# A change to a kernel

A Trainium2 kernel in Tile. Each change is traced through the code before it is run; then its result is given, and at the end why.

## The inputs

From the reference program:

~~~python
kernel_name = 'mk_gnn_preln_d2_gnn_r8_8c6726'
~~~

The reference program's inputs, by name, type and shape:

~~~text
x: float32 [6250, 128]
src: int32 [106250]
dst: int32 [106250]
L0_gnn_W: float32 [128, 128]
L0_gnn_b: float32 [128]
L1_gnn_Wq: float32 [128, 128]
L1_gnn_bq: float32 [128]
L1_gnn_Wk: float32 [128, 128]
L1_gnn_bk: float32 [128]
L1_gnn_Wv: float32 [128, 128]
L1_gnn_bv: float32 [128]
L1_gnn_gamma: float32 [128]
L1_gnn_beta: float32 [128]
~~~

## The kernel

This version passes the check below. Parts that the changes do not touch are left out, as marked.

~~~python
from contextlib import ExitStack
import concourse.bass as bass
import concourse.tile as tile
from concourse import mybir
from concourse._compat import with_exitstack
F32 = mybir.dt.float32
F16 = mybir.dt.float16
BF16 = mybir.dt.bfloat16
I32 = mybir.dt.int32
U16 = mybir.dt.uint16
U32 = mybir.dt.uint32
AF = mybir.ActivationFunctionType
OP = mybir.AluOpType
AX = mybir.AxisListType
PSUM = bass.MemoryType.PSUM
DRAM = bass.MemoryType.DRAM
DVE = mybir.EngineType.DVE
PE = mybir.EngineType.PE
P = 128
D = 128
H = 8
HD = D // H
W = D + H
G0 = 4
WIN = 64
PB = 15
CELLS = -(-PB // 2)
# ... lines 28 to 34 stand in the diff
PC = 16
CN = 5
CW = -(-P // CN)
CQ = 4
CR = 8
CL = 8
RUN = 128
SEG = 4
ENDS = 24
def groups(n, size):
    return [(i, min(size, n - i)) for i in range(0, n, size)]
class Kernel:
    def __init__(self, ctx, tc, x, srcp, dstp, srct, dstt, bases, firsts, wins, w0, b0, wq, bq, wk, bk, wv, bv,
                 gamma, beta, out, E):
        self.ctx, self.tc, self.nc = ctx, tc, tc.nc
        self.x, self.srcp, self.dstp, self.srct, self.dstt = x, srcp, dstp, srct, dstt
        self.bases, self.firsts, self.wins = bases, firsts, wins
        self.w0, self.b0, self.gamma, self.beta, self.out, self.E = w0, b0, gamma, beta, out, E
        self.qkv = ((wq, bq), (wk, bk), (wv, bv))
        self.N = x.shape[0]
        self.NB = -(-self.N // P)
        self.NP = self.NB * P
# ... lines 57 to 62 left out
        self.NT1 = self.NB * J
        assert self.N <= 8192 and self.EC <= 1024 and self.ER <= 1024 and self.ER % SEG == 0
        assert PB < self.NB <= 49 and BANK0 * self.NB <= 512 and (J - BANK0) * self.NB <= 512
# ... lines 66 to 73 left out
    def setup(self, early):
        self.early = early
        nc, tc, ctx, NB, N = self.nc, self.tc, self.ctx, self.NB, self.N
# ... lines 77 to 90 left out
        self.hp = hp = self.first_c.enter_context(tc.tile_pool(name="head", bufs=1))
        self.xs = xs = hp.tile([P, NB, D], F32, name="xs")
        nc.gpsimd.memset(xs[:, NB - 1, :], 0.0)
        for c, n in groups(NB - 1, 8):
# ... lines 95 to 108 left out
        for i, (w_, b_) in enumerate(self.qkv):
# ... lines 110 to 113 left out
        self.ident = const.tile([P, P], F32, name="ident")
        nc.vector.tensor_scalar(self.ident, diff, 0.0, None, op0=OP.is_equal)
        self.before = const.tile([P, P], F16, name="before")
        nc.vector.tensor_scalar(self.before, diff, 0.0, None, op0=OP.is_gt)
# ... lines 118 to 131 left out
        identb = self.identb = const.tile([P, P], BF16, name="identb")
        nc.scalar.copy(identb, self.ident)
        pid_i = hp.tile([P, 2], I32, name="pid_i")
        nc.gpsimd.iota(pid_i, pattern=[[P, 2]], base=0, channel_multiplier=1)
        self.pid = const.tile([P, 2], F32, name="pid")
        nc.scalar.copy(self.pid, pid_i)
# ... lines 138 to 142 left out
        nc.scalar.copy(self.slot_f, slot_f[:, :P])
        self.slot16 = const.tile([P, NS], F16, name="slot16")
        nc.scalar.copy(self.slot16, slot_f)
        self.lanes = self.nodes.tile([P, P, PT], F16, name="lanes")
        nc.scalar.copy(self.lanes, self.slot_f[:, :P, None].to_broadcast([P, P, PT]))
# ... lines 148 to 160 left out
    def transposed(self, pool, ps, h, n, room):
        nc = self.nc
        pt = ps.tile([P, 512], F32, name="ps_a")
        for j in range(n):
            nc.tensor.transpose(pt[:, j * P:(j + 1) * P], h[:, j, :], self.ident)
        hT = pool.tile([P, room, P], F32, name="hT")
        nc.scalar.copy(hT.rearrange("p a b -> p (a b)")[:, :n * P], pt[:, :n * P])
        return hT
    def head(self):
        nc, tc, const, NB, NP, N, ER = self.nc, self.tc, self.const, self.NB, self.NP, self.N, self.ER
# ... lines 171 to 175 left out
        self.gtab = self.dram.tile([NP, D], F32, name="gtab")
        gtab_v = self.gtab.rearrange("(b p) f -> p b f", p=P)
        self.end = self.nodes.tile([P, ER], F16, name="end", tag="end")
        with self.first_c:
            hp = self.hp
            hw = self.first_c.enter_context(tc.tile_pool(name="headw", bufs=2))
            ps = self.first_c.enter_context(tc.tile_pool(name="headps", bufs=2, space=PSUM))
            bad = self.bad
            lanes = hp.tile([P, P, BT], F16, name="lanes0")
            nc.scalar.copy(lanes, self.slot_f[:, :P, None].to_broadcast([P, P, BT]))
# ... lines 186 to 188 left out
            for g, n in groups(NB, 8):
# ... lines 190 to 198 left out
            nc.scalar.copy(df, d_i)
# ... lines 200 to 237 left out
            nc.vector.tensor_tensor(isf, isf, prev[:, :, None].to_broadcast([P, SEG, ENDS]), op=OP.mult)
# ... lines 239 to 257 left out
            for t0 in range(0, NE, HC):
                hi = hw.tile([P, NB, HC], F16, name="hi")
                nc.vector.tensor_tensor(hi, lanes[:, :NB, :HC],
                                        nblk[:, None, t0:t0 + HC].to_broadcast([P, NB, HC]), op=OP.is_equal)
                nc.vector.tensor_tensor(hi, hi, deg16[:, None, t0:t0 + HC].to_broadcast([P, NB, HC]), op=OP.mult)
                lo = hw.tile([P, P, HC], F16, name="lo")
                nc.vector.tensor_tensor(lo, lanes[:, :, :HC],
                                        nlane[:, None, t0:t0 + HC].to_broadcast([P, P, HC]), op=OP.is_equal)
# ... lines 266 to 273 left out
            for g, n in groups(NB, 4):
# ... lines 275 to 279 left out
                pw = ps.tile([P, 512], F32, name="ps_w")
                for j in range(n):
                    nc.tensor.matmul(pw[:, j * D:(j + 1) * D], hT[:, j, :], self.w0_sb, start=True, stop=True)
                nc.scalar.copy(xw[:, g:g + n, :].rearrange("p a b -> p (a b)"), pw[:, :n * D])
            for g, n in groups(NB, 7):
                nc.vector.tensor_tensor(xw[:, g:g + n, :], xw[:, g:g + n, :],
                                        self.dinv[:, g:g + n, None].to_broadcast([P, n, D]), op=OP.mult)
                nc.sync.dma_start(gtab_v[:, g:g + n, :], xw[:, g:g + n, :])
            self.starts(hp, ps, degs)
            for g, n in groups(NB, 7):
                nc.scalar.copy(self.xwp[:, g:g + n, 0, :], xw[:, g:g + n, :])
                nc.vector.tensor_sub(xw[:, g:g + n, :], xw[:, g:g + n, :], self.xwp[:, g:g + n, 0, :])
                nc.scalar.copy(self.xwp[:, g:g + n, 1, :], xw[:, g:g + n, :])
# ... lines 293 to 301 left out
            nc.vector.tensor_reduce(bad[:, 4:5], span, axis=AX.X, op=OP.add)
            self.wT = const.tile([P, 3, D], F32, name="wT")
            pt = ps.tile([P, 512], F32, name="ps_a")
            for i in range(3):
                nc.tensor.transpose(pt[:, i * D:(i + 1) * D], self.wqkv_n[:, i, :], self.ident)
            nc.scalar.activation(self.wT[:, 0, :], pt[:, :D], AF.Copy, scale=HD ** -0.5)
            nc.scalar.copy(self.wT[:, 1:, :].rearrange("p a b -> p (a b)"), pt[:, D:3 * D])
            nc.vector.tensor_scalar(self.bqkv_r[:, 0, :], self.bqkv_r[:, 0, :], HD ** -0.5, None, op0=OP.mult)
            left = hp.tile([P, 3 * D], F32, name="left")
            nc.vector.tensor_copy(left, self.bqkv_r.rearrange("p a b -> p (a b)"))
            self.biasp = const.tile([P, 3 * D], BF16, name="biasp")
            nc.vector.memset(self.biasp, 0.0)
            for i in range(3):
                part = hp.tile([P, 3 * D], BF16, name="bias_part")
                nc.vector.tensor_copy(part, left)
                nc.vector.tensor_sub(left, left, part)
                mask = hp.tile([P, 1], F32, name="mask")
                nc.vector.tensor_scalar(mask, self.pid[:, 0:1], float(i), None, op0=OP.is_equal)
                nc.vector.scalar_tensor_tensor(self.biasp, part, mask, self.biasp, op0=OP.mult, op1=OP.add)
    def starts(self, hp, ps, degs):
        nc, NB, n = self.nc, self.NB, PC + 1
# ... lines 323 to 337 left out
        nc.tensor.transpose(pt[:n, :P], at, self.ident)
# ... lines 339 to 341 left out
        self.offs = self.dram.tile([2, n, P], I32, name="offs")
# ... lines 343 to 356 left out
        nc.vector.tensor_copy(self.win_node, w[:, 2, :])
        room = hp.tile([P, self.NW], F32, name="room")
        nc.vector.scalar_tensor_tensor(room, self.win_row, -float(CR), w[:, 1, :], op0=OP.mult, op1=OP.add)
        nc.vector.tensor_scalar(room[:CQ * CW], room[:CQ * CW], float(P), None, op0=OP.is_gt, op1=OP.add,
                                accum_out=self.bad[:CQ * CW, 6:7])
    def gather(self, to, table, idx, t):
        self.nc.gpsimd.indirect_dma_start(
            out=to, out_offset=None, in_=table,
            in_offset=bass.IndirectOffsetOnAxis(ap=idx[:, t:t + 1], axis=0))
    def layer0(self):
        nc, tc, NB, NP, N, E, EC, ER, ET = self.nc, self.tc, self.NB, self.NP, self.N, self.E, self.EC, self.ER, self.ET
        const, dram = self.const, self.dram
        self.idx1 = idx1 = const.tile([P, NB, J], I32, name="idx1")
        self.kvptab = dram.tile([PB * P, 6 * D], BF16, name="kvptab")
        kvptab_v = self.kvptab.rearrange("(b p) f -> p b f", p=P)
        self.kvtab = kvtab = dram.tile([NP, 2 * D], F32, name="kvtab")
        kvtab_v = kvtab.rearrange("(b p) f -> p b f", p=P)
        self.htab = htab = dram.tile([NP, D], F32, name="htab")
# ... lines 375 to 380 stand in the diff
        self.drow = drow = dram.tile([-(-NB * CELLS // P) * P, P], BF16, name="drow")
        gtab_v = self.gtab.rearrange("(b p) f -> p b f", p=P)
        with ExitStack() as l0c:
            l0k = l0c.enter_context(tc.tile_pool(name="l0k", bufs=1))
            l0 = l0c.enter_context(tc.tile_pool(name="l0", bufs=2))
            fin = l0c.enter_context(tc.tile_pool(name="fin", bufs=3))
            finps = l0c.enter_context(tc.tile_pool(name="finps", bufs=2, space=PSUM))
            l0ps = l0c.enter_context(tc.tile_pool(name="l0ps", bufs=2, space=PSUM))
            perm = l0c.enter_context(tc.tile_pool(name="perm", bufs=1, space=PSUM))
            cbps = l0c.enter_context(tc.tile_pool(name="cbps", bufs=2, space=PSUM))
            held = []
            def free():
                return len(held) < 2 or not held[-2]
            def bank():
                assert free()
                held.append(True)
                return finps.tile([P, 512], F32, name="ps_f"), len(held) - 1
            def let_go(i):
# ... lines 399 to 408 left out
            nc.vector.tensor_tensor(loc0, dt_i[:, GA:, :],
                                    base_r[:, GA:, None].to_broadcast([P, self.NG0 - GA, G0]), op=OP.subtract)
            to_i = l0k.tile([1, self.NG0 + 1], I32, name="to_i")
            nc.vector.tensor_scalar(to_i, base_i, float(NODE0), -float(NODE0), op0=OP.max, op1=OP.add)
            acc = l0k.tile([P, NP - NODE0 + WIN], F32, name="acc")
            for c, n in groups(NP - NODE0 + WIN, 1024):
                nc.scalar.activation(acc[:, c:c + n], self.onef.to_broadcast([P, n]), AF.Copy, scale=0.0)
            pp = perm.tile([P, 2, 512], F32, name="pp")
            lower = pp.rearrange("p a b -> p (a b)")
            def big(name, dt, tag, n):
                return l0k.tile([P, max(ER, LT, NB * J)], dt, name=name, tag=tag)[:, :n]
# ... lines 420 to 437 left out
            def ti(n=None):
                return l0.tile([P, max(ER, NB * J)], I32, name="ti", bufs=3)[:, :n or ER]
# ... lines 440 to 446 left out
            def keys():
                s_i, d_i = self.rows["src"][:, :ER], self.rows["dst"][:, :ER]
                own = l0.tile([P, ER], F16, name="own16", tag="h16", bufs=2)
                nc.vector.tensor_tensor(own, d_i, s_i, op=OP.is_equal)
                nc.vector.scalar_tensor_tensor(own, own, 1.0, self.end, op0=OP.mult, op1=OP.mult,
# ... lines 452 to 464 left out
                nc.vector.tensor_tensor(past, past, own, op=OP.add)
# ... lines 466 to 471 left out
                nc.vector.scalar_tensor_tensor(pair16, own, 64.0, t, op0=OP.mult, op1=OP.add)
# ... lines 473 to 497 left out
            def positions():
# ... lines 499 to 506 left out
                for j in range(RT):
                    nc.tensor.transpose(lower[:, j * P:(j + 1) * P], pos[:, j * P:(j + 1) * P], self.ident)
# ... lines 509 to 535 left out
                for h, n in ((0, BANK0), (1, J - BANK0)):
                    nc.tensor.matmul(pp[:, h, :n * NB], zero16, self.slot16[:, :n * NB], start=True, stop=False,
                                     skip_group_check=True)
            def window(t):
# ... lines 540 to 547 left out
                hi = CELLS + min(int(most + 4.5 * most ** 0.5) // P, FAR - 1)
                if d0 < PB * P:
                    return max(int(d0), 0) // (2 * P), hi
                return CELLS + max(int(least - 4.5 * least ** 0.5), 0) // P, hi
            placed = []
            CELLS_IN = max(hi + 1 - lo for lo, hi in map(window, range(EC)))
            def lanes(t0, n):
                r["ol"] = l0.tile([P, 2, P, PT], F16, name="ol", bufs=2)
                nc.vector.tensor_tensor(r["ol"][:, 0, :, :n], self.lanes[:, :, :n],
                                        r["lane"][:, None, t0:t0 + n].to_broadcast([P, P, n]), op=OP.is_equal)
                nc.vector.tensor_tensor(r["ol"][:, 1, :, :n], r["ol"][:, 0, :, :n],
                                        r["b"][:, None, t0:t0 + n].to_broadcast([P, P, n]), op=OP.mult)
            def place(t):
# ... lines 561 to 565 left out
                oh = l0.tile([P, CELLS_IN * NB], F16, name="oh_tau", bufs=LAG + 4)
                nc.vector.tensor_scalar(oh[:, :(hi + 1 - lo) * NB], self.slot16[:, lo * NB:(hi + 1) * NB],
                                        r["code"][:, t:t + 1], None, op0=OP.is_equal)
                placed.append((t, lo, hi, oh, r["ol"], ola))
                if len(placed) > LAG:
                    put()
            def put():
                t, lo, hi, oh, ol, ola = placed.pop(0)
                for o in (ol[:, 1, :, t % PT], ola):
                    for h, f0, f1 in ((0, 0, BANK0), (1, BANK0, J)):
                        x0, x1 = max(lo, f0), min(hi + 1, f1)
                        if x0 < x1:
                            nc.tensor.matmul(pp[:, h, (x0 - f0) * NB:(x1 - f0) * NB], o,
                                             oh[:, (x0 - lo) * NB:(x1 - lo) * NB], start=False, stop=t == EC - 1,
                                             skip_group_check=True)
            def rows_of(table, what, c, m):
                pt, k = bank()
                nc.tensor.transpose(pt[:m, :P], what[:, c:c + m], self.ident)
                lt = fin.tile([P, P], BF16, name="lt", bufs=4)
                nc.scalar.copy(lt[:m, :], pt[:m, :P])
                let_go(k)
                nc.sync.dma_start(table[c:c + m, :], lt[:m, :])
            def unpack():
                vi = big("vi", I32, "big0", NB * J).rearrange("p (a b) -> p a b", b=J)
                for h, f0, f1 in ((0, 0, BANK0), (1, BANK0, J)):
                    v = pp[:, h, :(f1 - f0) * NB].rearrange("p (j b) -> p b j", b=NB)
                    nc.vector.tensor_scalar(vi[:, :, f0:f1], v, 1024.0, None, op0=OP.mult)
                bv = big("bv", F32, "big1", NB * J).rearrange("p (a b) -> p a b", b=J)
                nc.vector.tensor_scalar(bv, vi, 0.0, None, op0=OP.is_gt, op1=OP.add, accum_out=self.bad[:, 5:6])
                ai = ti(NB * J).rearrange("p (a b) -> p a b", b=J)
# ... lines 596 to 601 left out
                loc = big("loc", F32, "big2", NB * J).rearrange("p (a b) -> p a b", b=J)
                nc.vector.tensor_scalar(loc, ai, -1.0, None, op0=OP.add)
                r["loc"] = loc.rearrange("p a b -> p (a b)")
                r["rel"] = bv.rearrange("p a b -> p (a b)")[:, :NB * CELLS]
                rel = r["rel"].rearrange("p (a b) -> p a b", b=CELLS)
                nc.vector.scalar_tensor_tensor(rel, self.slot_f[:, None, :CELLS].to_broadcast([P, NB, CELLS]),
                                               -2.0 * P, idx1[:, :, :CELLS], op0=OP.mult, op1=OP.add)
            def flags():
# ... lines 610 to 619 left out
                nc.vector.tensor_reduce(fails[:, 0:1], sums, axis=AX.X, op=OP.add)
# ... lines 621 to 634 left out
                nc.vector.tensor_reduce(fails[:, 2:3], late, axis=AX.X, op=OP.add)
                total = l0k.tile([1, 1], F32, name="total")
                nc.vector.tensor_reduce(total, fails, axis=AX.X, op=OP.add)
                nc.vector.tensor_scalar(self.flag, total, 0.0, None, op0=OP.is_equal)
            wins = {}
            def fetch_windows(q):
                rows = l0.tile([P, 2, P], I32, name="win", bufs=2)
                m = CQ * CW
                nc.gpsimd.indirect_dma_start(
                    out=rows[:m].rearrange("p a b -> p (a b)"), out_offset=None, in_=self.wins,
                    in_offset=bass.IndirectOffsetOnAxis(ap=self.win_row[:m, q:q + 1], axis=0))
# ... lines 646 to 654 left out
                for i in range(2):
                    nc.tensor.transpose(pt[:, i * P:i * P + m], val[:m, i, :], self.ident[:m, :m])
                code = l0.tile([P, P], F32, name="win_code", bufs=2)
                nc.scalar.copy(code[:, :m], pt[:, :m])
                lane = l0.tile([P, P], F16, name="win_lane", bufs=2)
                nc.scalar.copy(lane[:, :m], pt[:, P:P + m])
# ... lines 661 to 663 left out
            def count_pair(b, j):
# ... lines 665 to 667 left out
                oh = l0.tile([P, 2, 256], F16, name="win_oh", bufs=4)
                ols = []
                for h in range(2):
                    w = w0 + h
                    if w % PT == 0:
                        n = min(PT, m - w)
                        wins["ol"] = l0.tile([P, P, PT], F16, name="win_ol", bufs=2)
                        nc.vector.tensor_tensor(wins["ol"][:, :, :n], self.lanes[:, :, :n],
                                                lane[:, None, w:w + n].to_broadcast([P, P, n]), op=OP.is_equal)
                    nc.vector.tensor_scalar(oh[:, h, :CN * NB], self.slot16[:, :CN * NB], code[:, w:w + 1], None,
                                            op0=OP.is_equal)
                    ols.append(wins["ol"][:, :, w % PT])
                counted.append((j, oh, ols))
                if len(counted) > 2:
                    put_counts()
            def put_counts():
                j, oh, ols = counted.pop(0)
                cb = cbps.tile([P, 512], F32, name="cb")
                for h in range(2):
                    nc.tensor.matmul(cb[:, h * CN * NB:(h + 1) * CN * NB], ols[h], oh[:, h, :CN * NB], start=True,
                                     stop=True)
                c0 = 2 * j * CN
                nc.scalar.copy(self.counts[:, c0:c0 + 2 * CN, :].rearrange("p n b -> p (n b)"), cb[:, :2 * CN * NB])
            prods, done = {}, {}
            def product(b, b0, b1):
# ... lines 693 to 701 left out
                if b1 == NB:
                    done[b] = prods.pop(b)
                    chains.append(finish0(b, done[b]))
            todo = [(12, keys, 0), (6, counts, 0), (3, offsets, 1)]
            todo += [(4.5, lambda i=i: rank(i), 0) for i in range((NB + 1) // 2)]
            todo.append((20, positions, 0))
            todo += [(0.5, lambda t=t: place(t), 0) for t in range(EC)]
            todo += [(0.3, put, 0)] * LAG + [(8, unpack, 0)]
            for table, what, cols in ((lrow, "loc", NB * J), (drow, "rel", NB * CELLS)):
                todo += [(0.7, lambda a=(table, what, c, m): rows_of(a[0], r[a[1]], *a[2:]), 1)
                         for c, m in groups(cols, P)]
            todo.append((6, flags, 1))
            more = []
            for b in range(PC):
                if b % CQ == 0:
                    more.append((0.1 if b else 1.0, lambda q=b // CQ: fetch_windows(q), 1))
                more += [(0.6, lambda b=b, j=j: count_pair(b, j), 0) for j in range(CW // 2)]
                more += [(1.0, lambda b=b, k=k, n=n: product(b, k, k + n), 0) for k, n in groups(NB, 17)]
            steps = self.NG0 - GA
            lists = [[todo, sum(c for c, _, _ in todo) / (steps - 14), 0.0],
                     [more, sum(c for c, _, _ in more) / (steps - 14), 0.0]]
            lists[1][2] = 4 * lists[1][1]
            chains = []
            def beside(k):
                for l in lists:
                    while l[0] and l[2] < l[1] * k:
# ... lines 728 to 730 left out
                        l[0].pop(0)
                        l[2] += c
                        f()
            def advance():
                for c in chains[:]:
                    if next(c, 0) == 0:
                        chains.remove(c)
            loads = {}
            def load0(b):
                own = fin.tile([P, D], F32, name="own", bufs=4)
                nc.sync.dma_start(own, gtab_v[:, b, :])
                xs = fin.tile([P, 1, D], F32, name="xs0", bufs=4)
# ... lines 743 to 747 left out
                loads[b] = own, xs
            def finish0(b, po=None):
                own, xs = loads.pop(b)
                if po is None:
                    if b + 1 < NB:
                        load0(b + 1)
                    mine = fin.tile([P, P], F32, name="mine")
                    nc.vector.tensor_copy(mine, acc[:, b * P - NODE0:(b + 1) * P - NODE0])
                    yield 1
                    while not free():
                        yield 1
                    po, k = bank()
                    nc.tensor.transpose(po[:, :P], mine, self.ident)
                    nc.vector.tensor_add(own, own, po[:, :P])
                    let_go(k)
                else:
                    nc.vector.tensor_add(own, own, po[:, :P])
                    done.pop(b)
                nc.vector.scalar_tensor_tensor(own, own, self.dinv[:, b:b + 1], self.b0_r, op0=OP.mult, op1=OP.add)
                nc.vector.scalar_tensor_tensor(xs[:, 0, :], own, 0.0, xs[:, 0, :], op0=OP.max, op1=OP.add)
                rs, nm = self.stats(fin, xs, 1, self.eps0)
                hs = fin.tile([P, D], F32, name="hs")
                nc.scalar.activation(hs, xs[:, 0, :], AF.Relu, bias=nm, scale=rs)
                nc.sync.dma_start(htab_v[:, b, :], hs)
                nc.sync.dma_start(xtab_v[:, b, :], xs[:, 0, :])
                yield 1
                while not free():
                    yield 1
                pw, k = bank()
                nc.tensor.transpose(pw[:, :P], hs, self.ident)
                hT = fin.tile([P, P], F32, name="hT")
                nc.scalar.copy(hT, pw[:, :P])
# ... lines 780 to 788 stand in the diff
                nc.vector.tensor_sub(q, pw[:, P:2 * P], qp[:, 0, :])
                let_go(k)
                if b < PB:
                    kvp = fin.tile([P, 3, 2 * D], BF16, name="kvp", bufs=1)
                    nc.scalar.copy(kvp[:, 0, :], kv)
                    r1 = fin.tile([P, 2 * D], F32, name="r1", bufs=1)
                    nc.vector.tensor_sub(r1, kv, kvp[:, 0, :])
                yield 1
                nc.scalar.copy(qp[:, 1, :], q)
                if b < PB:
                    nc.scalar.copy(kvp[:, 1, :], r1)
                nc.vector.tensor_sub(qp[:, 2, :], q, qp[:, 1, :])
                nc.sync.dma_start(qtab_v[:, b, :], qp.rearrange("p a b -> p (a b)"))
                if b < PB:
                    nc.vector.tensor_sub(kvp[:, 2, :], r1, kvp[:, 1, :])
                    nc.sync.dma_start(kvptab_v[:, b, :], kvp.rearrange("p a b -> p (a b)"))
            blocks = list(range(PC, NB))
            size = [min(G0, EC - g * G0) for g in range(self.NG0)]
            ohs, sums, ats = {}, {}, {}
            def onehot(g):
                n = size[g]
                oh = ohs[g] = l0.tile([P, G0, WIN], F32, name="oh", bufs=4)
                nc.vector.tensor_tensor(oh[:, :n, :], self.slot_f[:, None, :WIN].to_broadcast([P, n, WIN]),
                                        loc0[:, g - GA, :n, None].to_broadcast([P, n, WIN]), op=OP.is_equal)
            def add(g):
                c = (g - GA) // 8
                if (g - GA) % 8 == 0:
                    k = min(8, self.NG0 - g)
                    _, ats[c] = nc.values_load_multi_w_load_instructions(
                        to_i[0:1, g:g + k], engines=[DVE], min_val=0, max_val=NP - NODE0,
                        skip_runtime_bounds_check_because="a node's number, at most N - 1")
                a = acc[:, bass.ds(ats[c][(g - GA) % 8], WIN)]
                nc.vector.tensor_add(a, a, sums.pop(g))
                while blocks and self.done_at[blocks[0]] <= g:
                    chains.append(finish0(blocks.pop(0)))
# ... lines 824 to 826 left out
            for g in range(GA, self.NG0):
# ... lines 828 to 830 left out
                    self.gather(gt[:, j, :], self.gtab, idx0, g * G0 + j)
                if g + 3 < self.NG0:
                    onehot(g + 3)
                beside(g - GA + 1)
                oh = ohs.pop(g)
                ps = sums[g] = l0ps.tile([P, WIN], F32, name="ps")
                for j in range(n):
                    nc.tensor.matmul(ps, gt[:, j, :], oh[:, j, :], start=(j == 0), stop=(j == n - 1))
                if g > GA:
                    add(g - 1)
                advance()
            add(self.NG0 - 1)
            while chains:
                advance()
            assert not todo and not more and not blocks
    def layer1(self):
        nc, tc, NB = self.nc, self.tc, self.NB
        idx1 = self.idx1.rearrange("p a b -> p (a b)")
        kvtab_v = self.kvtab.rearrange("(b p) f -> p b f", p=P)
# ... lines 850 to 855 stand in the diff
            for b in range(PB):
                nc.scalar.dma_start(kvp[:, b].rearrange("p a b -> p (a b)"), self.kvptab[b * P:(b + 1) * P, :])
            l1 = l1c.enter_context(tc.tile_pool(name="l1", bufs=2))
            pqp = l1c.enter_context(tc.tile_pool(name="pqp", bufs=3, space=PSUM))
            kvps = l1c.enter_context(tc.tile_pool(name="kvps", bufs=2, space=PSUM))
            ohps = l1c.enter_context(tc.tile_pool(name="ohps", bufs=2, space=PSUM))
            pop = l1c.enter_context(tc.tile_pool(name="pop", bufs=1, space=PSUM))
# ... lines 863 to 873 stand in the diff
                    steps.append(far.pop(0))
                if near:
                    steps.append(near.pop(0))
            units = [(b, k) for b in range(NB) for k in range(len(steps))]
            blocks, state = {}, {}
            def load(b):
                lr = l1.tile([P, J * P], BF16, name="lr", bufs=3)
                src = self.lrow[b * J:(b + 1) * J, :]
                nc.sync.dma_start(lr, bass.AP(tensor=src.tensor, offset=src.offset, ap=[[0, P], [1, J * P]]))
                dr = l1.tile([P, CELLS * P], BF16, name="dr", bufs=2)
                src = self.drow[b * CELLS:(b + 1) * CELLS, :]
                nc.sync.dma_start(dr, bass.AP(tensor=src.tensor, offset=src.offset, ap=[[0, P], [1, CELLS * P]]))
                qb = l1.tile([P, 3 * D], BF16, name="qb", bufs=3)
                nc.sync.dma_start(qb, qtab_v[:, b, :])
                blocks[b] = [lr, qb, dr]
            def fetch(b, k):
                if k == 0 and b + 1 < NB:
                    load(b + 1)
# ... lines 892 to 913 stand in the diff
                            for h, x in mine:
                                nc.tensor.matmul(pk[:, i - c, :], ohD[:, h, i * P:(i + 1) * P],
# ... lines 916 to 937 stand in the diff
                nc.vector.tensor_reduce(att[:, :n * H], pr[:, :n, :].rearrange("p g (h d) -> p (g h) d", h=H),
                                        axis=AX.X, op=OP.add)
                nc.vector.tensor_scalar(att[:, :n * H], att[:, :n * H], -10.0, 10.0, op0=OP.max, op1=OP.min)
                ex = l1.tile([P, G1 * H], F32, name="ex", bufs=4)
# ... lines 942 to 958 stand in the diff
                c0 = b // CL * CL
# ... lines 960 to 976 stand in the diff
                    gather_up(*units[i - 4])
    def finish1(self, pool, g, n, nd, hs):
        nc, NB = self.nc, self.NB
        den = pool.tile([P, CL, H], F32, name="den")
        nc.vector.tensor_scalar(den[:, :n, :], nd[:, :n, D:], 1e-8, None, op0=OP.add)
        nc.vector.reciprocal(den[:, :n, :], den[:, :n, :])
        nc.vector.tensor_mul(nd[:, :n, :D].rearrange("p g (h d) -> p g h d", h=H),
                             nd[:, :n, :D].rearrange("p g (h d) -> p g h d", h=H),
                             den[:, :n, :, None].to_broadcast([P, n, H, HD]))
        nc.vector.tensor_add(hs[:, :n, :], hs[:, :n, :], nd[:, :n, :D])
        rs, nm = self.stats(pool, hs, n, self.eps1)
        for b in range(n):
            nc.scalar.activation(hs[:, b, :], hs[:, b, :], AF.Identity, bias=nm[:, b:b + 1], scale=rs[:, b:b + 1])
        nc.vector.tensor_mul(hs[:, :n, :], hs[:, :n, :], self.gamma_r[:, None, :].to_broadcast([P, n, D]))
        nc.vector.tensor_add(hs[:, :n, :], hs[:, :n, :], self.beta_r[:, None, :].to_broadcast([P, n, D]))
        nc.vector.tensor_add(hs[:, :n, :], hs[:, :n, :], self.x1[:, :n, :])
        full = min(n, NB - 1 - g)
        if full:
            nc.sync.dma_start(self.out[g * P:(g + full) * P, :].rearrange("(b p) f -> p b f", p=P), hs[:, :full, :])
        if full < n:
            nc.sync.dma_start(self.out[(NB - 1) * P:self.N, :], hs[:self.LAST, n - 1, :])
    def general(self):
        nc, tc, N, E, NB, NP, LAST, EC = self.nc, self.tc, self.N, self.E, self.NB, self.NP, self.LAST, self.ER
        GT = 8
        NT = -(-((E + NB * (P - 1)) // P) // GT) * GT
# ... lines 1002 to 1005 left out
        ident, before, upto = self.ident, self.before, self.upto
# ... lines 1007 to 1010 left out
        with ExitStack() as ctx:
            const = ctx.enter_context(tc.tile_pool(name="gconst", bufs=1))
# ... lines 1013 to 1031 left out
            work = first.enter_context(tc.tile_pool(name="gwork", bufs=2))
            dram = ctx.enter_context(tc.tile_pool(name="gdram", bufs=1, space=DRAM))
            psum = ctx.enter_context(tc.tile_pool(name="gpsum", bufs=2, space=PSUM))
            nc.gpsimd.memset(xs[:, NB - 1, :], 0.0)
            for c, n in groups(NB - 1, 8):
# ... lines 1037 to 1069 left out
            def offsets(k, r):
# ... lines 1071 to 1099 left out
                for h in range(2):
# ... lines 1101 to 1103 left out
                    nc.vector.tensor_scalar(r["acc_at"][:, s], pb[32 * k:32 * k + 1, :HT], float(W), None, op0=OP.mult)
# ... lines 1105 to 1122 left out
            def place(r, pp, t):
                oh = work.tile([P, NT], F16, name="oh_tau", bufs=2)
                nc.vector.tensor_scalar(oh, slot16, r["tau"][:, t:t + 1], None, op0=OP.is_equal)
# ... lines 1126 to 1129 left out
                for i in range(2):
                    for h in range(2):
                        nc.tensor.matmul(pp[:, i, h, :HT], ol[:, i, :], oh[:, h * HT:(h + 1) * HT],
# ... lines 1133 to 1146 left out
            def onehot(pool, r, t0, n):
                oh = pool.tile([P, n, P], F32, name="oh")
                nc.vector.tensor_tensor(oh, lane_f[:, None, :].to_broadcast([P, n, P]),
                                        r["loc"][:, t0:t0 + n, None].to_broadcast([P, n, P]), op=OP.is_equal)
                return oh
            def gather(to, table, r, t, n):
                nc.gpsimd.indirect_dma_start(
                    out=to, out_offset=None, in_=table,
                    in_offset=bass.IndirectOffsetOnAxis(ap=r["idx"][:, t:t + 1], axis=0),
# ... lines 1156 to 1168 left out
            def transposed(h, n):
                pt = psum.tile([P, 512], F32, name="ps_a")
                for j in range(n):
                    nc.tensor.transpose(pt[:, j * P:(j + 1) * P], h[:, j, :], ident)
                hT = small.tile([P, 4, P], F32, name="hT")
                nc.scalar.copy(hT.rearrange("p a b -> p (a b)")[:, :n * P], pt[:, :n * P])
# ... lines 1175 to 1178 left out
            for t0, n in groups(EC, HC):
                hi = work.tile([P, HC, NB], F16, name="oh_blk")
                nc.vector.tensor_tensor(hi[:, :n], slot16[:, None, :NB].to_broadcast([P, n, NB]),
                                        r0["blk"][:, t0:t0 + n, None].to_broadcast([P, n, NB]), op=OP.is_equal)
# ... lines 1183 to 1190 left out
            gtab = dram.tile([NP, D], F32, name="gtab")
            gtab_v = gtab.rearrange("(b p) f -> p b f", p=P)
            rs, nm = stats(xs, eps0)
            for g, n in groups(NB, 4):
# ... lines 1195 to 1198 left out
                pw = psum.tile([P, 512], F32, name="ps_b")
                for j in range(n):
                    nc.tensor.matmul(pw[:, j * D:(j + 1) * D], hT[:, j, :], w0_sb, start=True, stop=True)
                for j in range(n):
                    nc.scalar.activation(gs[:, g + j, :], pw[:, j * D:(j + 1) * D], AF.Copy, scale=dinv[:, g + j:g + j + 1])
# ... lines 1204 to 1211 left out
            with perm_pool as perm:
# ... lines 1213 to 1219 left out
                todo.append(lambda: offsets(1, r1))
                todo += [(lambda b=b: rank(r1, b)) for b in range(NB)]
                todo.append(lambda: positions(r1))
                todo += [(lambda t=t: place(r1, pp1, t)) for t in range(EC)]
                todo.append(lambda: unpack(1, r1, pp1))
                done = 0
                acc = nodes.tile([P, (NB + 1) * W], F32, name="acc")
                nc.vector.memset(acc, 0.0)
                with tc.tile_pool(name="l0", bufs=2) as l0:
                    for g in range(NG):
                        t0 = g * GT
                        gt = l0.tile([P, GT, D], F32, name="gt")
                        for j in range(GT):
                            gather(gt[:, j, :], gtab, r0, t0 + j, NP)
                        oh = onehot(l0, r0, t0, GT)
                        _, at = nc.values_load_multi_w_load_instructions(
                            r0["acc_at"][0:1, t0:t0 + GT], engines=[DVE], min_val=0, max_val=NB * W,
                            skip_runtime_bounds_check_because=SKIP)
                        for half, name in ((0, "ps_a"), (1, "ps_b")):
                            ps = psum.tile([P, 512], F32, name=name)
                            for i in range(4):
                                j = half * 4 + i
                                nc.tensor.matmul(ps[:, i * D:(i + 1) * D], oh[:, j, :], gt[:, j, :], start=True, stop=True)
# ... lines 1243 to 1249 left out
            second = ctx.enter_context(tc.tile_pool(name="second", bufs=2))
            hs = second.tile([P, NB, D], F32, name="hs", bufs=1)
            acc_v = acc.rearrange("p (b w) -> p b w", w=W)
            for g, n in groups(NB, 7):
# ... lines 1254 to 1261 left out
            kvtab = dram.tile([NP, 2 * D], F32, name="kvtab")
            kvtab_v = kvtab.rearrange("(b p) f -> p b f", p=P)
            rs, nm = stats(xs, eps0)
            for g, n in groups(NB, 4):
                for b in range(g, g + n):
                    nc.scalar.activation(hs[:, b, :], xs[:, b, :], AF.Relu, bias=nm[:, b:b + 1], scale=rs[:, b:b + 1])
                hT = transposed(hs[:, g:g + n, :], n)
                kv = second.tile([P, 4, 2 * D], F32, name="kvout")
                for j in range(n):
                    pw = psum.tile([P, 512], F32, name="ps_b")
                    nc.tensor.matmul(pw[:, :3 * D], hT[:, j, :], wT.rearrange("p a b -> p (a b)"), start=True, stop=True)
                    nc.vector.tensor_add(qs[:, g + j, :], pw[:, :D], bqkv_r[:, 0, :])
                    nc.vector.tensor_add(kv[:, j, :], pw[:, D:3 * D], bqkv_r[:, 1:, :].rearrange("p a b -> p (a b)"))
                nc.sync.dma_start(kvtab_v[:, g:g + n, :], kv[:, :n, :])
            qs_f = qs.rearrange("p b f -> p (b f)")
            G1 = 4
            with tc.tile_pool(name="l1", bufs=2) as l1, tc.tile_pool(name="psum1", bufs=2, space=PSUM) as psum1:
                for g in range(NT // G1):
                    t0 = g * G1
                    kv = l1.tile([P, G1, 2 * D], F32, name="kv", bufs=3)
                    for j in range(G1):
                        gather(kv[:, j, :], kvtab, r1, t0 + j, NP)
                    if g % 2 == 0:
                        _, at8 = nc.values_load_multi_w_load_instructions(
                            r1["acc_at"][0:1, t0:t0 + 8], engines=[DVE], min_val=0, max_val=NB * W,
# ... lines 1287 to 1292 left out
                    oh = onehot(l1, r1, t0, G1)
                    po = psum1.tile([P, G1, P], F32, name="po")
                    for j in range(G1):
                        nc.tensor.transpose(po[:, j, :], oh[:, j, :], ident)
                    ohT = l1.tile([P, G1, P], F32, name="ohT")
                    nc.scalar.copy(ohT, po)
                    pq = psum1.tile([P, G1, D], F32, name="pq")
                    for j in range(G1):
                        nc.tensor.matmul(pq[:, j, :], ohT[:, j, :], qs_f[:, bass.ds(qat[j], D)], start=True, stop=True)
                    pr = l1.tile([P, G1, D], F32, name="pr")
                    nc.vector.tensor_mul(pr, pq, kv[:, :, :D])
                    at_ = l1.tile([P, G1 * H], F32, name="att")
                    nc.vector.tensor_reduce(at_, pr.rearrange("p g (h d) -> p (g h) d", h=H), axis=AX.X, op=OP.add)
                    nc.vector.tensor_scalar(at_, at_, -10.0, 10.0, op0=OP.max, op1=OP.min)
                    wv_ = l1.tile([P, G1, W], F32, name="wv_")
                    nc.scalar.activation(wv_[:, :, D:], at_.rearrange("p (g h) -> p g h", g=G1), AF.Exp)
                    for j in range(G1):
                        nc.vector.tensor_mul(wv_[:, j, :D].rearrange("p (h d) -> p h d", h=H),
                                             kv[:, j, D:].rearrange("p (h d) -> p h d", h=H),
                                             wv_[:, j, D:, None].to_broadcast([P, H, HD]))
                    for half, name in ((0, "ps_a"), (1, "ps_b")):
                        ps = psum.tile([P, 512], F32, name=name)
                        for i in range(2):
                            j = half * 2 + i
                            nc.tensor.matmul(ps[:, i * W:(i + 1) * W], oh[:, j, :], wv_[:, j, :], start=True, stop=True)
                        for i in range(2):
                            a = acc[:, bass.ds(at[half * 2 + i], W)]
                            nc.vector.tensor_add(a, a, ps[:, i * W:(i + 1) * W])
            den = small.tile([P, NB, H], F32, name="den", bufs=1)
            nc.vector.tensor_scalar(den, acc_v[:, :NB, D:], 1e-8, None, op0=OP.add)
            nc.vector.reciprocal(den, den)
            for g, n in groups(NB, 7):
                s = slice(g, g + n)
                for b in range(g, g + n):
                    nc.vector.tensor_mul(acc_v[:, b, :D].rearrange("p (h d) -> p h d", h=H),
                                         acc_v[:, b, :D].rearrange("p (h d) -> p h d", h=H),
                                         den[:, b, :, None].to_broadcast([P, H, HD]))
                nc.vector.tensor_add(hs[:, s, :], hs[:, s, :], acc_v[:, s, :D])
            rs, nm = stats(hs, eps1)
            for g, n in groups(NB, 8):
                s = slice(g, g + n)
                for b in range(g, g + n):
                    nc.scalar.activation(hs[:, b, :], hs[:, b, :], AF.Identity, bias=nm[:, b:b + 1], scale=rs[:, b:b + 1])
# ... lines 1336 to 1343 left out
    def build(self):
        self.const_pool = self.ctx.enter_context(self.tc.tile_pool(name="const", bufs=1))
        self.dram = self.ctx.enter_context(self.tc.tile_pool(name="dram", bufs=1, space=DRAM))
# ... lines 1347 to 1362 left out
def kernel(**inputs):
# ... lines 1364 to 1374 left out
    def lanes(a, fill):
        tiles = -(-cols // G0) * G0
# ... lines 1377 to 1393 left out
~~~

## The check

Each version is built for the chip and then run in the instruction-level simulator with its race detector on. The run must end, and the outputs must be finite and agree with the reference within bounds. A version can fail by a data race, a semaphore race, a deadlock, NaN or inf, wrong values, a read of memory that it has not written, or a refusal by the build. The simulator fills memory that was never written with NaN and refuses most reads of bytes that still belong to an earlier tile. Tile gives a tile its slot at its first write; tiles of one tag take their slots in the order in which the code first writes them, while other ready work may be reordered; a deadlock over slots is found when the kernel is built. The race detector takes semaphore waits and drains, with what follows from them, as order. Queue order serves between TensorE's matmuls and transposes, except in the row-tile case below; on another engine it does not order a compute instruction's write after an earlier compute instruction's read, whatever the distance. It also counts as data races, when nothing orders them, two engines on one PSUM bank and 32-partition quadrant, reads included; two matmuls from different row tiles of one tiling mode into one bank and quadrant; and two Pool instructions in which different Q7 cores both read or both write the same 16 partitions, the cores being counted from each operand's start partition. A wait on an engine's compute instruction covers its earlier compute instructions. Most reads of SBUF or PSUM bytes last written under another tensor's name are refused, padding included.

## Change 1, to the kernel above

~~~diff
--- before.py
+++ after.py
@@ -28,7 +28,7 @@
 FAR = 12
 J = CELLS + FAR
 BANK0 = 10
-G1 = 3
+G1 = 4
 BT = 16
 PT = 8
 LAG = 6
@@ -375,6 +375,8 @@
         htab_v = htab.rearrange("(b p) f -> p b f", p=P)
         self.qtab = qtab = dram.tile([NP, 3 * D], BF16, name="qtab")
         qtab_v = qtab.rearrange("(b p) f -> p b f", p=P)
+        self.owntab = dram.tile([NP, D], F32, name="owntab")
+        owntab_v = self.owntab.rearrange("(b p) f -> p b f", p=P)
         self.xtab = xtab = dram.tile([NP, D], F32, name="xtab")
         xtab_v = xtab.rearrange("(b p) f -> p b f", p=P)
         self.lrow = lrow = dram.tile([-(-NB * J // P) * P, P], BF16, name="lrow")
@@ -780,9 +782,11 @@
                 yield 1
                 nc.tensor.matmul(pw[:, P:4 * P], hT, self.wT.rearrange("p a b -> p (a b)"), start=True, stop=False)
                 nc.tensor.matmul(pw[:, P:4 * P], self.onesb, self.biasp, start=False, stop=True)
-                kv = fin.tile([P, 2 * D], F32, name="kvout")
-                nc.scalar.copy(kv, pw[:, 2 * P:4 * P])
+                qkv = fin.tile([P, 3 * D], F32, name="kvout")
+                nc.scalar.copy(qkv, pw[:, P:4 * P])
+                kv = qkv[:, D:]
                 nc.sync.dma_start(kvtab_v[:, b, :], kv)
+                nc.sync.dma_start(owntab_v[:, b, :], qkv[:, :D])
                 qp = fin.tile([P, 3, D], BF16, name="qp")
                 q = fin.tile([P, D], F32, name="q")
                 nc.scalar.copy(qp[:, 0, :], pw[:, P:2 * P])
@@ -850,6 +854,7 @@
         htab_v = self.htab.rearrange("(b p) f -> p b f", p=P)
         xtab_v = self.xtab.rearrange("(b p) f -> p b f", p=P)
         qtab_v = self.qtab.rearrange("(b p) f -> p b f", p=P)
+        owntab_v = self.owntab.rearrange("(b p) f -> p b f", p=P)
         with ExitStack() as l1c:
             l1k = l1c.enter_context(tc.tile_pool(name="l1k", bufs=1))
             kvp = l1k.tile([P, PB, 3, 2 * D], BF16, name="kvp")
@@ -863,11 +868,7 @@
             identb, pid = self.identb, self.pid
             po2 = pop.tile([P, 2, 256], F32, name="po2")
             far = [(list(range(CELLS + c, CELLS + c + n)), "far") for c, n in groups(FAR, G1)]
-            near = [(list(range(c, min(c + G1, CELLS))), "near") for c in range(0, CELLS, G1)]
-            if len(near[-1][0]) < G1:
-                near[-1] = (near[-1][0] + [J], "near")
-            else:
-                near.append(([J], "near"))
+            near = [(list(range(c, c + n)), "near") for c, n in groups(CELLS, G1)]
             steps = []
             while far or near:
                 if far:
@@ -892,22 +893,21 @@
                 lr, qb, dr = blocks[b]
                 tiles, kind = steps[k]
                 n = len(tiles)
-                m = n - 1 if tiles[-1] == J else n
                 j0 = tiles[0]
                 ohT = l1.tile([P, G1 * P], BF16, name="ohT", bufs=4)
-                nc.vector.tensor_scalar(ohT[:, :m * P], lr[:, j0 * P:(j0 + m) * P], pid[:, 0:1], None,
+                nc.vector.tensor_scalar(ohT[:, :n * P], lr[:, j0 * P:(j0 + n) * P], pid[:, 0:1], None,
                                         op0=OP.is_equal)
                 if kind == "far":
-                    kv = l1.tile([P, G1, 2 * D], F32, name="kv", bufs=11)
+                    kv = l1.tile([P, G1, 2 * D], F32, name="kv", bufs=9)
                     for i, j in enumerate(tiles):
                         self.gather(kv[:, i, :], self.kvtab, idx1, b * J + j)
                 else:
-                    kv = l1.tile([P, G1, 2 * D], F32, name="kvn", bufs=6)
+                    kv = l1.tile([P, G1, 2 * D], F32, name="kvn", bufs=5)
                     ohD = l1.tile([P, 2, G1 * P], BF16, name="ohD", bufs=3)
                     for i in range(2):
-                        nc.vector.tensor_scalar(ohD[:, i, :m * P], dr[:, j0 * P:(j0 + m) * P], pid[:, i:i + 1], None,
+                        nc.vector.tensor_scalar(ohD[:, i, :n * P], dr[:, j0 * P:(j0 + n) * P], pid[:, i:i + 1], None,
                                                 op0=OP.is_equal)
-                    for c, w in groups(m, 2):
+                    for c, w in groups(n, 2):
                         pk = kvps.tile([P, 2, 2 * D], F32, name="pk")
                         for i in range(c, c + w):
                             mine = [(h, x) for h in range(2) if 2 * tiles[i] + h < PB for x in range(3)]
@@ -916,22 +916,20 @@
                                                  kvp[:, 2 * tiles[i] + h, x, :], start=(h, x) == mine[0],
                                                  stop=(h, x) == mine[-1])
                         nc.scalar.copy(kv[:, c:c + w, :], pk[:, :w, :])
-                    if m < n:
-                        nc.sync.dma_start(kv[:, m, :], kvtab_v[:, b, :])
                 pq = pqp.tile([P, 512], F32, name="pq")
                 for i in range(n):
-                    left = identb if i == m else ohT[:, i * P:(i + 1) * P]
+                    left = ohT[:, i * P:(i + 1) * P]
                     for x in range(3):
                         nc.tensor.matmul(pq[:, i * D:(i + 1) * D], left, qb[:, x * D:(x + 1) * D], start=(x == 0),
                                          stop=(x == 2))
                 ot = ohps.tile([P, G1, P], F32, name="ot")
-                for i in range(m):
+                for i in range(n):
                     nc.tensor.matmul(ot[:, i, :], ohT[:, i * P:(i + 1) * P], identb, start=True, stop=True)
                 oh = l1.tile([P, G1, P], F32, name="oh1", bufs=6)
-                nc.scalar.copy(oh[:, :m, :], ot[:, :m, :])
-                state[b, k] = [kv, oh, n, m, pq]
+                nc.scalar.copy(oh[:, :n, :], ot[:, :n, :])
+                state[b, k] = [kv, oh, n, pq]
             def weigh(b, k):
-                kv, oh, n, m, pq = state[b, k]
+                kv, oh, n, pq = state[b, k]
                 pr = l1.tile([P, G1, D], F32, name="pr")
                 nc.vector.tensor_mul(pr[:, :n, :], pq.rearrange("p (a b) -> p a b", b=D)[:, :n, :], kv[:, :n, :D])
                 att = l1.tile([P, G1 * H], F32, name="att")
@@ -942,17 +940,16 @@
                 nc.scalar.activation(ex[:, :n * H], att[:, :n * H], AF.Exp)
                 wv_ = l1.tile([P, G1, W], F32, name="wv_", bufs=4)
                 nc.scalar.activation(wv_[:, :n, D:], att[:, :n * H].rearrange("p (g h) -> p g h", h=H), AF.Exp)
-                state[b, k] = [kv, oh, n, m, ex, wv_]
+                state[b, k] = [kv, oh, n, ex, wv_]
             def gather_up(b, k):
-                kv, oh, n, m, ex, wv_ = state.pop((b, k))
+                kv, oh, n, ex, wv_ = state.pop((b, k))
                 ex = ex[:, :n * H].rearrange("p (g h) -> p g h", h=H)
                 nc.vector.tensor_mul(wv_[:, :n, :D].rearrange("p g (h d) -> p g h d", h=H),
                                      kv[:, :n, D:].rearrange("p g (h d) -> p g h d", h=H),
                                      ex[:, :, :, None].to_broadcast([P, n, H, HD]))
                 po = po2[:, b % 2, :W]
                 for i in range(n):
-                    left = self.ident if i == m else oh[:, i, :]
-                    nc.tensor.matmul(po, left, wv_[:, i, :], start=(k == 0 and i == 0),
+                    nc.tensor.matmul(po, oh[:, i, :], wv_[:, i, :], start=(k == 0 and i == 0),
                                      stop=(k == len(steps) - 1 and i == n - 1))
                 if k + 1 < len(steps):
                     return
@@ -960,17 +957,42 @@
                 cn = min(CL, NB - c0)
                 if b == c0:
                     self.nd = l1.tile([P, CL, W], F32, name="nd")
-                    self.hs = l1.tile([P, CL, D], F32, name="hs1")
-                    nc.sync.dma_start(self.hs[:, :cn, :], htab_v[:, c0:c0 + cn, :])
-                    self.x1 = l1.tile([P, CL, D], F32, name="x1")
-                    nc.sync.dma_start(self.x1[:, :cn, :], xtab_v[:, c0:c0 + cn, :])
                 nc.scalar.copy(self.nd[:, b - c0, :], po)
                 if b + 1 == c0 + cn:
+                    nc.vector.tensor_add(self.nd[:, :cn, :], self.nd[:, :cn, :], self.mine[:, :cn, :])
                     self.finish1(l1, c0, cn, self.nd, self.hs)
+            def own_edges(c0):
+                cn = min(CL, NB - c0)
+                self.hs = l1.tile([P, CL, D], F32, name="hs1")
+                nc.sync.dma_start(self.hs[:, :cn, :], htab_v[:, c0:c0 + cn, :])
+                self.x1 = l1.tile([P, CL, D], F32, name="x1")
+                nc.sync.dma_start(self.x1[:, :cn, :], xtab_v[:, c0:c0 + cn, :])
+                qo = l1.tile([P, CL, D], F32, name="qo", bufs=1)
+                nc.sync.dma_start(qo[:, :cn, :], owntab_v[:, c0:c0 + cn, :])
+                kvo = l1.tile([P, CL, 2 * D], F32, name="kvo", bufs=1)
+                nc.sync.dma_start(kvo[:, :cn, :], kvtab_v[:, c0:c0 + cn, :])
+                yield 1
+                nc.vector.tensor_mul(qo[:, :cn, :], qo[:, :cn, :], kvo[:, :cn, :D])
+                att = l1.tile([P, CL * H], F32, name="atto", bufs=1)
+                nc.vector.tensor_reduce(att[:, :cn * H], qo[:, :cn, :].rearrange("p g (h d) -> p (g h) d", h=H),
+                                        axis=AX.X, op=OP.add)
+                nc.vector.tensor_scalar(att[:, :cn * H], att[:, :cn * H], -10.0, 10.0, op0=OP.max, op1=OP.min)
+                yield 1
+                self.mine = mine = l1.tile([P, CL, W], F32, name="mine1", bufs=1)
+                nc.scalar.activation(mine[:, :cn, D:], att[:, :cn * H].rearrange("p (g h) -> p g h", h=H), AF.Exp)
+                yield 1
+                nc.vector.tensor_mul(mine[:, :cn, :D].rearrange("p g (h d) -> p g h d", h=H),
+                                     kvo[:, :cn, D:].rearrange("p g (h d) -> p g h d", h=H),
+                                     mine[:, :cn, D:, None].to_broadcast([P, cn, H, HD]))
+            own = iter(())
             load(0)
             for i in range(len(units) + 4):
                 if i < len(units):
                     fetch(*units[i])
+                    if units[i][0] % CL == 0 and units[i][1] == 0:
+                        own = own_edges(units[i][0])
+                    if units[i][0] % CL == 0 or i % len(steps) == 0:
+                        next(own, 0)
                 if 0 <= i - 2 < len(units):
                     weigh(*units[i - 2])
                 if 0 <= i - 4:
~~~

### Trace

1. Hunks in order.
   - `G1` goes from 3 to 4, so every `[.., G1, ..]` tile of `layer1` widens.
   - `owntab` is a new DRAM tile [NP, 128] F32.
   - `finish0`: tag `kvout` grows from 2D to 3D; q is copied out as well and stored to `owntab`.
   - `layer1` takes the view `owntab_v`.
   - `near` loses the extra tile J.
   - `fetch`: `m` becomes `n`; `kv` bufs 11 to 9, `kvn` bufs 6 to 5; the own-edge DMA and the identity operands go.
   - `weigh` and `gather_up`: the state tuple loses `m`; the loads of `hs1` and `x1` leave; an add of `self.mine` comes before `finish1`.
   - `own_edges` is a new generator with tags `hs1`, `x1`, `qo`, `kvo`, `atto`, `mine1`, driven from the main loop.

2. Steps. `CELLS = -(-15 // 2)` = 8, `FAR` = 12, `J` = 20. `groups(FAR, 4)` gives three far groups, [8..11], [12..15], [16..19]; near gives [0..3], [4..7]. The printed loop parts alternate, so `steps` is far, near, far, near, far: 5 entries. Every group has n = 4. `lr[:, j0 * P:(j0 + n) * P]` ends at 20*P for the last far group, inside `[P, J * P]`. `dr` ends at 8*P, inside `CELLS * P`. These close.

3. PSUM. Does `ot` overflow its bank? [P, 4, 128] F32 is 2048 bytes, exactly one bank. `pq` uses columns up to 512, also one bank. `pk` is 2*256*4 = 2048 bytes. Banks: 3 + 2 + 2 + 1 = 8. Each `ot` matmul stays in one bank, which meets the limit the Trainium skill's PSUM page gives. For tile 7, `2 * 7 + 1 = 15` fails `< PB`, so only h = 0 is summed, with matching start and stop. Closed.

4. Accumulation in `po2`. The first matmul has `k == 0 and i == 0`, the last `k == 4 and i == 3`. Units reach `gather_up` in order, so one block's group ends on TensorE before the next starts. The halves share a bank, but no second group is open when `start` clears the bits. The next block's matmul and the scalar copy out are ordered by Tile's bank dependency. Closed.

5. Slots. Fetch is unit i, weigh i-2, gather i-4. `pq` holds three units and has 3 bufs; `oh1` holds five and has 6; `kv` and `kvn` live for five units in all, with 9 and 5 bufs; `wv_` and `ex` span three units, with 4. No slot must be taken before its holder can be released. Closed.

6. `finish0`. `nc.scalar.copy(qkv, pw[:, P:4 * P])` copies 384 F32 columns into [P, 384]. `kv = qkv[:, D:]` feeds the `kvtab` store, `kvp` and `r1` as before. `owntab_v[:, b, :]` receives `qkv[:, :D]`, query with bias, for every b. `wT` and `bqkv_r` were scaled by `HD ** -0.5`, and `biasp` is made after that scaling, so the value is the right query. Closed.

7. SBUF. `l1` grows by about 30 KiB: `kv` 3072 bytes, `kvn` 2048, `oh1` 3072, `kvo` 8192, `qo` 4096, `mine1` 4352 and smaller ones. Much of const and nodes is left out, so the total cannot be formed.

8. `own_edges` arithmetic. `qo * kvo[:, :cn, :D]` reduces per head, is clamped to ±10, is exponentiated into `mine[:, :cn, D:]`, then scales v into `mine[:, :cn, :D]`. That is the removed J tile's term. `qo`, `kvo` and `mine` are SBUF operands on VectorE and ScalarE, all legal. The tables are written in `layer0` under the same names. For `c0 = 0` the generator runs at i = 0, 1, 2, 3, all in block 0. Closed for the values themselves.

9. Lifetime of `self.hs`, `self.x1`, `self.mine`. Does the next chunk's generator rebind them before the previous chunk finishes? Blocks 0..7 are units 0..39. Unit 39 = (7, 4) is gathered when i - 4 = 39, at i = 43. At i = 40 the unit is (8, 0): `own = own_edges(units[i][0])` and `next(own, 0)` run at once, executing `self.hs = l1.tile(...)` and `self.x1 = l1.tile(...)` for chunk 8. At i = 42, (8, 2), the third call executes `self.mine = mine = l1.tile(...)`. At i = 43 the fourth call fills `mine[:, :cn, :D]`, and only then does `gather_up(7, 4)` run `nc.vector.tensor_add(self.nd..., self.mine[:, :cn, :])` and `self.finish1(l1, c0, cn, self.nd, self.hs)`.

10. So chunk 0 is finished with the own edges, hidden rows and residual rows of blocks 8..15. Before the change, `hs1` was loaded in `gather_up` at `b == c0`, after the previous chunk's `finish1`. Does any line hold the old tiles? `finish1` takes `self.hs` and reads `self.x1` at call time; none is saved per chunk. `PB < self.NB` makes NB at least 16, so at least two chunks exist and the swap is certain. The last chunk keeps its own binding, but its `hs` has already been altered in place by the earlier `finish1`.

11. Does this hang? Old `mine1` (one buf) loses all later readers once rebound, so its release does not wait on the add at i = 43; `qo` and `kvo` are freed inside the generator. Tile orders the accesses it sees, to the wrong tiles. No deadlock or race follows.

12. The chunk before the last. Its `gather_up` uses `cn` = 8, while the rebound tiles belong to the last chunk, with `cn = min(CL, NB - c0)`. If NB is not a multiple of 8, `self.mine[:, :8, :]`, `hs[:, :8]` and `x1[:, :8]` are read beyond the written columns. For NB = 49, `mine` holds one block and seven are read; those bytes in the single `mine1` slot were last written under the earlier `mine1` tile. The check refuses such a read during the run, before any output is compared. If NB is a multiple of 8, every read is written and the result is finite but wrong.

13. The printed assert bounds NB to 16 to 49. Of the values in that range only 16, 24, 32, 40 and 48 give a full last chunk.

14. Forecast: the early rebinding is certain and cannot pass. With a partial last chunk, the stale read in the `self.mine` add comes first; with a full one, wrong values at the comparison. The partial case is the more likely.

Verdict before the run: it reads memory that it has not written, or goes out of bounds (chance of passing: 2 in 100).

### Result

The version read memory that it had not written, or went out of bounds.

~~~text
RuntimeError: Attempt to read data for sbuf tensor mine1_30437 (id: 5212) accessed memory that's potentially conflicting with
  - mine1_28090 (line 981, id: 4883)
~~~

## Trying a fix

Steps 9 and 12 found this fault: `mine1_30437` is likely the last chunk's `self.mine`, and `mine1_28090` (id 4883) the earlier holder of its single slot. A repair can rebind `self.hs`, `self.x1` and `self.mine` only after the previous `finish1`.

~~~diff
--- before.py
+++ after.py
@@ -964,8 +964,8 @@
             def own_edges(c0):
                 cn = min(CL, NB - c0)
-                self.hs = l1.tile([P, CL, D], F32, name="hs1")
-                nc.sync.dma_start(self.hs[:, :cn, :], htab_v[:, c0:c0 + cn, :])
-                self.x1 = l1.tile([P, CL, D], F32, name="x1")
-                nc.sync.dma_start(self.x1[:, :cn, :], xtab_v[:, c0:c0 + cn, :])
+                hs = l1.tile([P, CL, D], F32, name="hs1")
+                nc.sync.dma_start(hs[:, :cn, :], htab_v[:, c0:c0 + cn, :])
+                x1 = l1.tile([P, CL, D], F32, name="x1")
+                nc.sync.dma_start(x1[:, :cn, :], xtab_v[:, c0:c0 + cn, :])
                 qo = l1.tile([P, CL, D], F32, name="qo", bufs=1)
                 nc.sync.dma_start(qo[:, :cn, :], owntab_v[:, c0:c0 + cn, :])
@@ -979,7 +979,9 @@
                 nc.vector.tensor_scalar(att[:, :cn * H], att[:, :cn * H], -10.0, 10.0, op0=OP.max, op1=OP.min)
                 yield 1
+                yield 1
+                yield 1
+                self.hs, self.x1 = hs, x1
                 self.mine = mine = l1.tile([P, CL, W], F32, name="mine1", bufs=1)
                 nc.scalar.activation(mine[:, :cn, D:], att[:, :cn * H].rearrange("p (g h) -> p g h", h=H), AF.Exp)
-                yield 1
                 nc.vector.tensor_mul(mine[:, :cn, :D].rearrange("p g (h d) -> p g h d", h=H),
                                      kvo[:, :cn, D:].rearrange("p g (h d) -> p g h d", h=H),
~~~

The generator's fifth part now runs at k = 4 of a chunk's first block, one unit after the previous `finish1` at k = 3. It ends there, in time even for a one-block chunk. `hs1` and `x1` hold two chunks in the pool's two slots, and `mine1` keeps one slot because its old reader comes earlier. SBUF does not grow. The remaining risk is a second fault behind the first, such as a race or a value outside its bounds. Chance of passing: 90 in 100.

The patched version passed the check.

The run confirms that rebinding after the previous `finish1` clears the refusal and that the values agree; the patched version was not run on a chip. The patch cures the fault and keeps the early loads. It gives up the unit between the Exp and the value product, and their earlier start. It rests on five steps per block: with fewer, a one-block last chunk would never reach the fifth part.

## Why change 1 failed

The deciding rule, refusal of bytes last written under another tensor's name, comes from the check. Before the change the loads of `hs1` and `x1` stood in `gather_up` at `b == c0`, after the previous chunk's `finish1`, and own edges were part of a per-block tile.

The code settles harm on a chip: every chunk but the last would add another chunk's own edges and rows.

The trace in hindsight. The forecast before the first run was right. Steps 9 and 12 decided it.

Step 12's "seven are read" counts the unwritten blocks alone: for NB = 49 the add reads eight blocks of `mine`, seven of them unwritten.

Step 7's growth recounts to 31,040 bytes, so "about 30 KiB" stands. Step 13 left NB open; the refusal shows a partial last chunk, so NB is not a multiple of 8.

The failing run ended before its outputs were compared, so it did not show step 10's wrong values from `hs`, `x1` and `mine`; those follow from the code. The patched version lacks them, since all three names are rebound together at k = 4, after the previous chunk's `finish1` at k = 3.

To carry over. When a software-pipelined loop's loads move ahead of the previous chunk's finish, check that each chunk keeps its own tile handles until its last use and has enough slots, and check every chunk boundary, the one before a partial last chunk included.
